# A change to a kernel

A Trainium2 kernel in raw Bass. Each change is traced through the code before it is run; then its result is given, and at the end why.

## The inputs

From the reference program:

~~~python
kernel_name = 'mk_gnn_resnorm_d2_gnn_r32_6c0a6a'
~~~

The reference program's inputs, by name, type and shape:

~~~text
x: float32 [3125, 128]
src: int32 [50000]
dst: int32 [50000]
edge_weight: float32 [50000]
L0_gnn_W_msg: float32 [128, 128]
L0_gnn_b_msg: float32 [128]
L0_gnn_W_ih: float32 [384, 128]
L0_gnn_W_hh: float32 [384, 128]
L0_gnn_b_ih: float32 [384]
L0_gnn_b_hh: float32 [384]
L1_gnn_We0: float32 [256, 128]
L1_gnn_be0: float32 [128]
L1_gnn_Wn0: float32 [256, 128]
L1_gnn_bn0: float32 [128]
L1_gnn_We1: float32 [384, 128]
L1_gnn_be1: float32 [128]
L1_gnn_Wn1: float32 [256, 128]
L1_gnn_bn1: float32 [128]
L1_gnn_We2: float32 [384, 128]
L1_gnn_be2: float32 [128]
L1_gnn_Wn2: float32 [256, 128]
L1_gnn_bn2: float32 [128]
~~~

## The kernel

This version passes the check below. Parts that the changes do not touch are left out, as marked.

~~~python
from contextlib import ExitStack
import concourse.bass as bass
from concourse import mybir
F32 = mybir.dt.float32
BF16 = mybir.dt.bfloat16
F16 = mybir.dt.float16
I32 = mybir.dt.int32
U32 = mybir.dt.uint32
ALU = mybir.AluOpType
ACT = mybir.ActivationFunctionType
AXIS_X = mybir.AxisListType.X
P = 128
NODES = 3125
EDGES = 50000
D = 128
GRU_STEPS = 5
EPS = 1e-5
WINDOWS = -(-NODES // P)
# ... lines 19 to 36 stand in the diff
    def on(self, ins):
        self.n += 1
        ins.then_inc(self.sem, 1)
        return self.base + self.n
def build(nc, x, xT, src, dst, edge_weight, W_msgT, b_msg, W_ihT, W_hhT, b_ih, b_hh,
          We0, be0, Wn0, bn0, We1, be1, Wn1, bn1, We2, be2, Wn2, bn2, out, debug=None):
    ctx = ExitStack()
    with ctx:
        psum = ctx.enter_context(nc.psum_tensor("psum", [P, 8, CHUNK], F32))
        def sb(name, shape, dt):
            return ctx.enter_context(nc.sbuf_tensor(name, shape, dt))
        keep = {
            "ident": sb("ident", [P, P], F32),
# ... lines 50 to 56 stand in the diff
        dst_rows = nc.dram_tensor("dst_rows", (STEPS * P,), BF16, kind="Internal").ap()
        tables = [nc.dram_tensor(f"{name}_table", (P, STEPS), dt, kind="Internal").ap()
                  for name, dt in (("src", I32), ("dst", F32), ("weight", F32))]
# ... lines 60 to 69 stand in the diff
                ("largest", [P, 3]))}
            step_tables(nc, src, dst, edge_weight, (xT, W_msgT, b_msg, W_ihT, W_hhT, b_ih, b_hh),
# ... lines 72 to 78 stand in the diff
            gated_steps(nc, psum, keep, hT, params, adj)
            if debug:
                debug("h5", nc, {"hT": hT})
        x1 = sb("x1", [P, WINDOWS, D], F32)
        add_and_norm(nc, "_0", x1, x, None, psum, keep, hT)
        if debug:
            debug("x1", nc, {"hT": hT})
        edge_layers(nc, ((We0, be0, Wn0, bn0), (We1, be1, Wn1, bn1), (We2, be2, Wn2, bn2)),
                    psum, keep, hT, dst_rows, tables, debug)
        add_and_norm(nc, "_1", x1, None, out, psum, keep, hT)
def clear_semaphores(nc):
    used = sorted(int(n) for n in nc.released_uncleared_semaphores)
    with nc.Block() as block:
        @block.sync
        def _(sp):
            start = 0
            for i in range(1, len(used) + 1):
                if i == len(used) or used[i] != used[i - 1] + 1:
                    sp.sem_clear(range(used[start], used[i - 1] + 1))
                    start = i
def step_tables(nc, src, dst, edge_weight, l0_inputs, psum, keep, hT, params, dst_rows, tables):
    xT, W_msgT, b_msg, W_ihT, W_hhT, b_ih, b_hh = l0_inputs
    with ExitStack() as ctx:
        def sb(name, shape, dt):
            return ctx.enter_context(nc.sbuf_tensor(name, shape, dt))
        def sem(name):
            return ctx.enter_context(nc.semaphore(name))
        W = WINDOWS
        whole = EDGES // P
        rest = EDGES - whole * P
        q_full = whole // P
        q_rows = whole - q_full * P
        raw = {n: sb(f"raw_{n}", [P, TCH, P], dt) for n, dt in
# ... lines 112 to 147 stand in the diff
        block = ctx.enter_context(nc.Block())
        @block.gpsimd
        def _(pool):
# ... lines 151 to 161 stand in the diff
            def after(ins):
# ... lines 163 to 296 stand in the diff
            for n, dram in (("dst", dst), ("src", src), ("weight", edge_weight)):
                full = dram[0:q_full * P * P].rearrange("(q r p) -> r q p", p=P, r=P)
                sp.dma_start(raw[n][:, 0:q_full, :], full).then_inc(edges_in[n], 16)
                part = dram[q_full * P * P:whole * P].rearrange("(r p) -> r p", p=P)
                sp.dma_start(raw[n][0:q_rows, q_full, :], part).then_inc(edges_in[n], 16)
                tail = dram[whole * P:EDGES].rearrange("(r p) -> r p", r=1)
                sp.dma_start(raw[n][q_rows:q_rows + 1, q_full, 0:rest], tail).then_inc(edges_in[n], 16)
            sp.dma_start(hT[:, 0:NODES], xT).then_inc(loads, 16)
            for name, dram in (("w_msg", W_msgT), ("w_ih", W_ihT), ("w_hh", W_hhT)):
                sp.dma_start(params[name][:], dram).then_inc(loads, 16)
            sp.dma_start(params["b_rep"][:], b_msg.rearrange("(a n) -> a n", a=1)
                         .broadcast_to([P, D])).then_inc(loads, 16)
# ... lines 309 to 311 left out
            sp.wait_ge(vec, done["tables"])
            for name, made in zip(tables, (src_e, dst_e, weight_e)):
                sp.dma_start(name, made[:]).then_inc(tables_out, 16)
            sp.wait_ge(vec, done["dst_t"])
            for q in range(TCH):
                n = min(P, STEPS - q * P)
                sp.dma_start(dst_rows[q * P * P:(q * P + n) * P].rearrange("(r p) -> r p", p=P),
                             dst_t[0:n, q, :]).then_inc(tables_out, 16)
            sp.wait_ge(tables_out, 16 * (TCH + 3))
            sp.wait_ge(loads, 7 * 16)
def build_adjacency(nc, psum, keep, adj):
    with ExitStack() as ctx:
        def sb(name, shape, dt):
# ... lines 325 to 426 stand in the diff
    return range(4 * g, min(4 * g + 4, WINDOWS))
def gated_steps(nc, psum, keep, hT, params, adj):
    with ExitStack() as ctx:
        def sb(name, shape, dt):
            return ctx.enter_context(nc.sbuf_tensor(name, shape, dt))
        def sem(name):
            return ctx.enter_context(nc.semaphore(name))
# ... lines 434 to 440 stand in the diff
        limits = sb("limits", [P, 3], F32)
        scales = sb("scales", [P, 2], F32)
        w_msg, w_ih, w_hh, b_rep, b_i, b_h = (
            params[k] for k in ("w_msg", "w_ih", "w_hh", "b_rep", "b_i", "b_h"))
        setup = sem("l0_setup")
        limit = sem("limit")
        messages = sem("messages")
        scaled = sem("scaled")
        high = sem("high")
# ... lines 450 to 459 left out
        M_BANKS, AGG_BANK = (0, 1, 2), 3
        R_BANK, Z_BANK, IN_BANK, HN_BANK = 4, 5, 6, 7
        AHEAD = len(M_BANKS)
        EARLY = 5
        EXPONENT, TOP, TWICE = 0x7F800000, float((127 + 127 + 14) << 23), float((127 + 127) << 23)
        at = {}
        block = ctx.enter_context(nc.Block())
        @block.vector
        def _(dve):
            m = Marks(setup)
            def after(ins):
                dve.wait_ge(setup, m.on(ins))
            m.on(nc.vector.tensor_tensor(b_rz[:], b_i[:, 0:2], b_h[:, 0:2], ALU.add))
            dve.wait_ge(limit, 1)
            after(nc.vector.tensor_reduce(of_all[:], psum[0:3, R_BANK, 0:P], AXIS_X, ALU.max))
            at["spread3"] = m.on(nc.vector.tensor_scalar(spread3[:], keep["ident"][0:3, 0:3], of_all[:, 0:1],
                                                         None, ALU.mult))
            dve.wait_ge(limit, 2)
            after(nc.vector.tensor_copy(limits[:], psum[:, Z_BANK, 0:3]))
            after(nc.vector.tensor_scalar(limits[:, 0:1], limits[:, 0:1], 1.0, float(D), ALU.max, ALU.mult))
            after(nc.vector.scalar_tensor_tensor(out=limits[:, 0:1], in0=limits[:, 0:1],
                                                 scalar=limits[:, 1:2], in1=limits[:, 2:3],
                                                 op0=ALU.mult, op1=ALU.add))
            after(nc.vector.tensor_scalar(limits[:, 0:1], limits[:, 0:1], 1e-30, None, ALU.max))
            bits = scales[:].bitcast(I32)
            after(nc.vector.tensor_scalar(bits[:, 1:2], limits[:, 0:1].bitcast(I32), EXPONENT, None,
# ... lines 486 to 490 left out
            dve.sem_inc(h_new, CHUNKS)
            def scale(s, g):
                k = len(group_tiles(g))
                dve.wait_ge(messages, s * CHUNKS + g + 1)
                nc.vector.scalar_tensor_tensor(
# ... lines 496 to 498 left out
                    op0=ALU.mult, op1=ALU.add).then_inc(scaled, 1)
            def split(s, g):
                k = len(group_tiles(g))
                dve.wait_ge(high, s * CHUNKS + g + 1)
                nc.vector.tensor_tensor(parts[:, 4 * g:4 * g + k, 1, :],
                                        scaled_m[:, g % 2, 0:k * P].rearrange("p (t d) -> p t d", d=P),
                                        parts[:, 4 * g:4 * g + k, 0, :], ALU.subtract).then_inc(low, 1)
# ... lines 506 to 515 left out
            def gate(at, cols, n_cols):
                h_c = hT[:, cols]
                first = at * 3 - 3
                dve.wait_ge(r_on, at)
                nc.vector.scalar_tensor_tensor(
                    out=n[:, 0:n_cols], in0=psum[:, HN_BANK, 0:n_cols], scalar=b_h[:, 2:3],
                    in1=r[:, 0:n_cols], op0=ALU.add, op1=ALU.mult).then_inc(inner, 1)
                dve.wait_ge(inner, first + 1)
                nc.vector.tensor_tensor(n[:, 0:n_cols], psum[:, IN_BANK, 0:n_cols], n[:, 0:n_cols],
                                        ALU.add).then_inc(n_pre, 1)
                dve.wait_ge(n_on, at)
                nc.vector.tensor_tensor(r[:, 0:n_cols], h_c, n[:, 0:n_cols],
                                        ALU.subtract).then_inc(inner, 1)
                dve.wait_ge(inner, first + 2)
                dve.wait_ge(z_on, at)
                nc.vector.tensor_tensor(r[:, 0:n_cols], r[:, 0:n_cols], z[:, 0:n_cols],
                                        ALU.mult).then_inc(inner, 1)
                dve.wait_ge(inner, first + 3)
                nc.vector.tensor_tensor(h_c, r[:, 0:n_cols], n[:, 0:n_cols],
                                        ALU.add).then_inc(h_new, 1)
                dve.wait_ge(h_new, at + CHUNKS)
# ... lines 537 to 553 left out
        def _(pe):
            def make_messages(s, g):
# ... lines 556 to 558 left out
                for i, t in enumerate(group_tiles(g)):
                    mm = nc.tensor.matmul(psum[:, M_BANKS[g % AHEAD], i * P:(i + 1) * P],
                                          hT[:, t * P:(t + 1) * P], w_msg[:], start=True, stop=True)
                mm.then_inc(messages, 1)
            def sum_over(cols, n_cols, windows):
                for w in windows:
                    for part in range(2):
                        mm = nc.tensor.matmul(psum[:, AGG_BANK, 0:n_cols], parts[:, w, part, :],
# ... lines 567 to 569 left out
            def sum_chunk(at, cols, n_cols):
                pe.wait_ge(agg_out, at - 1)
                sum_over(cols, n_cols, range(WINDOWS)).then_inc(summed, 1)
            def gate_products(at, slot, cols, n_cols):
                pe.wait_ge(h_new, at + CHUNKS - 1)
# ... lines 575 to 577 left out
                pe.wait_ge(agg_out, at)
                for bank, g, alone in ((R_BANK, 0, False), (Z_BANK, 1, False), (IN_BANK, 2, True)):
                    mm = nc.tensor.matmul(psum[:, bank, 0:n_cols], w_ih[:, g * D:(g + 1) * D],
                                          agg[:, slot, 0:n_cols], start=alone, stop=True)
                mm.then_inc(gates, 1)
            nc.tensor.transpose(psum[0:3, R_BANK, 0:P], params["largest"][:], keep["ident"][:]).then_inc(limit, 1)
            pe.wait_ge(setup, at["spread3"])
            nc.tensor.matmul(psum[:, Z_BANK, 0:3], keep["ones"][0:3, :], spread3[:],
                             start=True, stop=True).then_inc(limit, 1)
            def sum_groups(s, groups, to_make):
                for g in groups:
                    pe.wait_ge(low, s * CHUNKS + g + 1)
                    mm = sum_over(slice(0, CHUNK), CHUNK, group_tiles(g))
# ... lines 591 to 619 left out
        def _(act):
# ... lines 621 to 668 left out
def add_and_norm(nc, tag, v, base, result, psum, keep, hT):
    with ExitStack() as ctx:
        def sb(name, shape, dt):
            return ctx.enter_context(nc.sbuf_tensor(name + tag, shape, dt))
        def sem(name):
            return ctx.enter_context(nc.semaphore(name + tag))
        BATCHES = (range(0, 1), range(1, 3), range(3, 5), range(5, 7))
        stats = sb("stats", [P, WINDOWS, 6], F32)
        moments = sb("moments", [P, WINDOWS, 2], F32)
        spread = sb("spread", [P, WINDOWS], F32)
# ... lines 679 to 681 left out
        vec = sem("vec_n")
# ... lines 683 to 687 left out
        full = WINDOWS - 1
        at = {}
        def tiles(batch):
# ... lines 691 to 697 left out
        block = ctx.enter_context(nc.Block())
        @block.sync
        def _(sp):
            if base is not None:
                for b, batch in enumerate(BATCHES):
                    for to, dram in parts(base, batch):
                        if b == len(BATCHES) - 1:
                            sp.wait_ge(cleared, 1)
                        sp.dma_start(to, dram).then_inc(base_in[b], 16)
            if result is not None:
                n = 0
                for batch in BATCHES:
                    sp.wait_ge(scaled, tiles(batch)[-1] + 1)
                    for rows, dram in parts(result, batch):
                        sp.dma_start(dram, rows).then_inc(stored, 16)
                        n += 16
                sp.wait_ge(stored, n)
        @block.tensor
        def _(pe):
            for g in range(CHUNKS):
                for i, t in enumerate(group_tiles(g)):
                    mm = nc.tensor.transpose(psum[:, g, i * P:(i + 1) * P], hT[:, t * P:(t + 1) * P],
                                             keep["ident"][:])
                mm.then_inc(turned, 1)
            if result is None:
                for g in range(CHUNKS):
                    pe.wait_ge(scaled, group_tiles(g)[-1] + 1)
                    for i, t in enumerate(group_tiles(g)):
                        mm = nc.tensor.transpose(psum[:, g, i * P:(i + 1) * P], v[:, t, :],
                                                 keep["ident"][:])
                    mm.then_inc(back, 1)
        @block.vector
        def _(dve):
# ... lines 731 to 758 left out
        def _(act):
            nc.scalar.preload_act_table(ACT.Sqrt)
            for b, batch in enumerate(BATCHES):
                ts = slice(tiles(batch)[0], tiles(batch)[-1] + 1)
                act.wait_ge(vec, at[b])
                nc.scalar.activation(spread[:, ts], spread[:, ts], ACT.Sqrt).then_inc(rooted, 1)
            if result is None:
                for g in range(CHUNKS):
                    n = chunk_width(g)
                    act.wait_ge(back, g + 1)
                    nc.scalar.activation(hT[:, g * CHUNK:g * CHUNK + n], psum[:, g, 0:n],
                                         ACT.Copy).then_inc(back_out, 1)
def edge_layers(nc, weights, psum, keep, hT, dst_rows, tables, debug):
    with ExitStack() as ctx:
        def sb(name, shape, dt):
            return ctx.enter_context(nc.sbuf_tensor(name, shape, dt))
# ... lines 775 to 778 left out
            "weight": sb("weight", [P, STEPS], F32),
# ... lines 780 to 810 left out
def node_stage(nc, tag, update, products, psum, hT, t, p_dram, loads=(), tables=None,
               dst_rows=None):
    with ExitStack() as ctx:
        def sb(name, shape, dt):
            return ctx.enter_context(nc.sbuf_tensor(name + tag, shape, dt))
        def sem(name):
            return ctx.enter_context(nc.semaphore(name + tag))
# ... lines 818 to 829 left out
        pairs = [range(a, min(a + 2, WINDOWS)) for a in range(0, WINDOWS, 2)] if products else []
# ... lines 831 to 833 left out
        def bank(i, half):
            k = len(pairs[i])
            return psum[:, i % P_BANKS, 0:k * 2 * D].rearrange("p (k h d) -> p k h d", k=k, h=2)[:, :, half, :]
        block = ctx.enter_context(nc.Block())
        @block.sync
        def _(sp):
# ... lines 840 to 859 left out
        def _(pool):
            if products:
                if update:
                    pool.wait_ge(updated, CHUNKS)
                nc.gpsimd.memset(t["agg_t"][:], 0.0).then_inc(made, 1)
            if tables is not None:
                pool.wait_ge(tabs, 48)
        @block.tensor
        def _(pe):
# ... lines 869 to 882 left out
            for i, pair in enumerate(pairs):
# ... lines 884 to 888 left out
                for k, w in enumerate(pair):
                    mm = nc.tensor.matmul(psum[:, i % P_BANKS, k * 2 * D:(k + 1) * 2 * D],
# ... lines 891 to 895 left out
        def _(act):
# ... lines 897 to 920 left out
        def _(dve):
# ... lines 922 to 942 left out
def edge_pass(nc, tag, Wc, psum, keep, t, is_first, p_dram, e_before, e_after, next_loads):
    with ExitStack() as ctx:
        def sb(name, shape, dt):
            return ctx.enter_context(nc.sbuf_tensor(name + tag, shape, dt))
        def sem(name):
            return ctx.enter_context(nc.semaphore(name + tag))
        WIDE = QUAD * P
        ROWS, BEFORE, AFTER = 8, 4, 3
        AT_ONCE = 4
        w_c = sb("w_c", [P, D], F32)
        rows = sb("rows", [P, ROWS, WIDE], F32)
        before = sb("before", [P, BEFORE, WIDE], F32)
        after = sb("after", [P, AFTER, WIDE], F32)
# ... lines 956 to 963 left out
        spread = sem("spread")
# ... lines 965 to 972 left out
        def windows_of(q, engine):
            n = min(AT_ONCE, QUADS - q) * QUAD
            _, windows = nc.values_load_multi_w_load_instructions(
# ... lines 976 to 978 left out
        block = ctx.enter_context(nc.Block())
        @block.gpsimd
        def _(pool):
            for q in range(QUADS):
                if q >= ROWS:
                    pool.wait_ge(summed, q - ROWS + 1)
                for m in range(QUAD):
                    s = q * QUAD + m
                    nc.gpsimd.indirect_dma_start(
                        out=rows[:, q % ROWS, m * D:(m + 1) * D], out_offset=None, in_=p_dram,
                        in_offset=bass.IndirectOffsetOnAxis(ap=t["src_i"][:, s:s + 1].bitcast(U32), axis=0),
                    ).then_inc(rows_in[q % ROWS], 16)
# ... lines 991 to 1061 left out
        def _(act):
            nc.scalar.preload_act_table(ACT.Relu)
            def relu(q):
                e = rows[:, q % ROWS, :]
                act.wait_ge(added, q + 1)
                nc.scalar.activation(e, e, ACT.Relu).then_inc(e_on, 1)
            def take(q):
                act.wait_ge(e_turned, q + 1)
                if q >= AFTER:
                    act.wait_ge(stored[q % AFTER], 16 * (q // AFTER))
                nc.scalar.activation(after[:, q % AFTER, :], psum[:, T_BANKS[q % len(T_BANKS)], 0:WIDE],
                                     ACT.Copy).then_inc(after_on, 1)
            for q in range(QUADS):
                relu(q)
                if e_after is not None and q >= 1:
                    take(q - 1)
            if e_after is not None:
                take(QUADS - 1)
# ... lines 1080 to 1085 left out
                nc.vector.tensor_scalar(hot, hot, keep["lane_f"][:, 0:1], None, ALU.is_equal
                                        ).then_inc(hot_t_on, 1)
            def weighted_hot(q, m):
                s = q * QUAD + m
                nc.vector.tensor_scalar(hot_w[:, q % 2, m, :], keep["col_f"][:], t["dst_loc"][:, s:s + 1],
                                        t["weight"][:, s:s + 1], ALU.is_equal, ALU.mult).then_inc(hot_on, 1)
# ... lines 1092 to 1134 left out
    laid = []
    for name in _INS:
        a = np.asarray(inputs[name])
        laid.append((name, np.ascontiguousarray(a.T if name in _TRANSPOSED else a)))
# ... lines 1139 to 1149 left out
~~~

## The check

Each version is built for the chip and then run in the instruction-level simulator with its race detector on. The run must end, and the outputs must be finite and agree with the reference within bounds. A version can fail by a data race, a semaphore race, a deadlock, NaN or inf, wrong values, a read of memory that it has not written, or a refusal by the build. The simulator fills memory that was never written with NaN and refuses most reads of bytes that still belong to an earlier tile. The race detector takes semaphore waits and drains, with what follows from them, as order. Queue order serves between TensorE's matmuls and transposes, except in the row-tile case below; on another engine it does not order a compute instruction's write after an earlier compute instruction's read, whatever the distance. It also counts as data races, when nothing orders them, two engines on one PSUM bank and 32-partition quadrant, reads included; two matmuls from different row tiles of one tiling mode into one bank and quadrant; and two Pool instructions in which different Q7 cores both read or both write the same 16 partitions, the cores being counted from each operand's start partition. A wait on an engine's compute instruction covers its earlier compute instructions. Most reads of SBUF or PSUM bytes last written under another tensor's name are refused, padding included.

## Change 1, to the kernel above

~~~diff
--- before.py
+++ after.py
@@ -19,18 +19,22 @@
 PADDED = WINDOWS * P
 LAST = NODES - (WINDOWS - 1) * P
 TILES = -(-EDGES // P)
-EVAC_DVE = (1, 3, 5)
 TCH = 4
-GROUP = 2
-MAX_PAIRS = -(-(EDGES // P + 4 * WINDOWS) // GROUP)
+SPANS = 8
+SPAN = -(-NODES // SPANS)
+BAND = P // SPANS
+BANDS = -(-NODES // BAND)
+BAND_STEPS = EDGES // P + BANDS
+HOT_BATCH = 8
+BAND_ROOM = -(-BAND_STEPS // HOT_BATCH) * HOT_BATCH
+SPAN_MUL, SPAN_SHIFT = 1341, 19
 QUAD = 4
 QUADS = -(-(EDGES // P + WINDOWS) // QUAD)
 STEPS = QUADS * QUAD
 HOT_CHUNKS = (0, 8, 32, 64, QUADS)
 CHUNK = 512
 CHUNKS = -(-NODES // CHUNK)
-CENTER = NODES // 2
-NO_NODE = 100000.0
+NO_NODE = 4095
 class Marks:
     def __init__(self, sem, base=0):
         self.sem, self.base, self.n = sem, base, 0
@@ -50,7 +54,6 @@
             "ones": sb("ones", [P, P], F32),
             "lane_f": sb("lane_f", [P, 1], F32),
             "col_f": sb("col_f", [P, P], F32),
-            "pairs_i": sb("pairs_i", [1, WINDOWS, 3], I32),
             "win_i": sb("win_i", [1, STEPS], I32),
         }
         hT = sb("hT", [P, PADDED], F32)
@@ -60,10 +63,12 @@
         with ExitStack() as l0:
             def l0_sb(name, shape, dt):
                 return l0.enter_context(nc.sbuf_tensor(name, shape, dt))
-            for name in ("src_c", "dst_c"):
-                keep[name] = l0_sb(name, [P, STEPS], F32)
-            keep["node_room"] = l0_sb("node_h", [P, 3 * CHUNK * 2 + P], F16)
-            keep["node_h"] = keep["node_room"][:, 0:PADDED]
+            keep["band_i"] = l0_sb("band_i", [1, BAND_ROOM], I32)
+            keep["band_end"] = l0_sb("band_end", [1, BANDS], I32)
+            room = keep["gate_room"] = l0_sb("gate_room", [P, 3 * CHUNK], F32)
+            keep["place_f"] = room[:, 0:BAND_ROOM]
+            keep["key_h"] = room[:, BAND_ROOM:2 * BAND_ROOM].bitcast(F16)[:, 0:BAND_ROOM]
+            keep["span_h"] = room[:, 2 * BAND_ROOM:3 * CHUNK].bitcast(F16)[:, 0:SPAN]
             params = {name: l0_sb(name, shape, F32) for name, shape in (
                 ("w_msg", [P, D]), ("w_ih", [P, 3 * D]), ("w_hh", [P, 3 * D]),
                 ("b_rep", [P, D]), ("b_i", [P, 3]), ("b_h", [P, 3]),
@@ -72,7 +77,7 @@
                         psum, keep, hT, params, dst_rows, tables)
             if debug:
                 debug("tables", nc, keep)
-            adj = l0_sb("adj", [P, WINDOWS, NODES], F16)
+            adj = l0_sb("adj", [P, WINDOWS, SPANS * SPAN], F16)
             build_adjacency(nc, psum, keep, adj)
             if debug:
                 debug("adj", nc, {"adj": adj})
@@ -112,36 +117,38 @@
                (("dst", I32), ("src", I32), ("weight", F32))}
         rows = {"dst": sb("rows_dst", [P, TCH, P], F32), "src": sb("rows_src", [P, TCH, P], F32),
                 "weight": raw["weight"]}
-        dst_h = sb("dst_h", [P, TCH * P], F16)
-        counts = sb("counts", [P, W + 1], F32)
-        step_f = sb("step_f", [P, STEPS], F32)
+        rows["key"] = sb("rows_key", [P, TCH, P], F32)
+        rows["place"] = sb("rows_place", [P, TCH, P], F32)
+        span_i = sb("span_i", [P, TCH, P], I32)
+        HALF = BANDS // 2
+        OTHERS = W - 1
+        step_f = sb("step_f", [P, BAND_ROOM], F32)
+        step_i = sb("step_i", [P, BAND_ROOM], I32)
         lane_i = sb("lane_i", [P, 1], I32)
-        tri = sb("tri", [P, P], F32)
-        edge_i = sb("edge_i", [W, 2], I32)
-        edge_f = sb("edge_f", [W, 2], F32)
-        size_f = sb("size_f", [W, 1], F32)
-        size_i = sb("size_i", [W, 1], I32)
-        size_g = sb("size_g", [W, 1], F32)
-        bounds = sb("bounds", [W, 5], F32)
+        lane_q = sb("lane_q", [P, TCH], F32)
+        band_start = sb("band_start", [P, BANDS], F32)
+        full_below = sb("full_below", [P, TCH, BANDS], F32)
+        first_step = sb("first_step", [P, 3], F32)
+        reached = sb("reached", [P, 2, BAND_ROOM], F32)
+        reached_w = sb("reached_w", [P, STEPS], F32)
+        band_of = sb("band_of", [P, BAND_ROOM], F32)
+        band_tile = sb("band_tile", [P, BAND_ROOM], F32)
+        win_of = sb("win_of", [P, STEPS], F32)
+        win_tile = sb("win_tile", [P, STEPS], F32)
+        pick = sb("pick", [P, TCH, BAND_ROOM], F32)
+        pick_w = sb("pick_w", [P, TCH, STEPS], F32)
         src_e = sb("src_e", [P, STEPS], I32)
         dst_e = sb("dst_e", [P, STEPS], F32)
         weight_e = sb("weight_e", [P, STEPS], F32)
-        flags = sb("flags", [W, 2, STEPS], F32)
-        names = sb("names", [W, P], F32)
-        tile_of = sb("tile_of", [P, STEPS], F32)
-        lane_q = sb("lane_q", [P, TCH], F32)
-        pick = sb("pick", [P, TCH, STEPS], F32)
-        below = pick[:].rearrange("p q s -> p (q s)")[:, 0:TCH * P].bitcast(F16)[:, 0:TCH * P]
-        step_i = pick[:, TCH - 1, :].bitcast(I32)
         dst_t = sb("dst_t", [P, TCH, P], BF16)
         edges_in = {n: sem(f"{n}_in") for n in raw}
         padded = sem("padded")
         iotas = sem("iotas")
         vec = sem("vec")
-        small = sem("small")
+        counted = sem("counted")
+        spread = sem("spread_t")
         picked = sem("picked")
         turned = sem("turned")
-        raw_turned = sem("raw_turned")
         loads = sem("l0_loads")
         tables_out = sem("tables_out")
         done = {}
@@ -151,11 +158,13 @@
             nc.gpsimd.memset(raw["dst"][:, TCH - 1, :], int(NO_NODE)).then_inc(padded, 1)
             nc.gpsimd.memset(raw["src"][:, TCH - 1, :], 0).then_inc(padded, 1)
             nc.gpsimd.memset(raw["weight"][:, TCH - 1, :], 0.0).then_inc(padded, 1)
-            nc.gpsimd.iota(step_i, [[1, STEPS]], 0, 0).then_inc(iotas, 1)
+            nc.gpsimd.iota(step_i[:], [[1, BAND_ROOM]], 0, 0).then_inc(iotas, 1)
             nc.gpsimd.iota(lane_i[:], [[0, 1]], 0, 1).then_inc(iotas, 1)
             nc.gpsimd.memset(keep["ones"][:], 1.0).then_inc(iotas, 1)
-            nc.gpsimd.iota(keep["node_h"], [[1, PADDED]], -CENTER, 0,
+            nc.gpsimd.iota(keep["span_h"], [[1, SPAN]], 0, 0,
                            allow_small_or_imprecise_dtypes=True).then_inc(iotas, 1)
+        def over_banks(bank, n):
+            return psum[:, bank:bank + 2, :].rearrange("p b c -> p (b c)")[:, 0:n]
         @block.vector
         def _(dve):
             v = Marks(vec)
@@ -163,134 +172,136 @@
                 dve.wait_ge(vec, v.on(ins))
             dve.wait_ge(iotas, 3)
             v.on(nc.vector.memset(dst_t[:, TCH - 1, :], 0.0))
-            v.on(nc.vector.tensor_copy(step_f[:], step_i))
+            v.on(nc.vector.tensor_copy(step_f[:], step_i[:]))
             v.on(nc.vector.tensor_copy(keep["lane_f"][:], lane_i[:]))
-            v.on(nc.vector.memset(counts[:, 0:1], 0.0))
             after(nc.vector.tensor_copy(keep["col_f"][:], step_i[:, 0:P]))
             v.on(nc.vector.tensor_scalar(keep["ident"][:], keep["col_f"][:], keep["lane_f"][:, 0:1],
                                          None, ALU.is_equal))
-            v.on(nc.vector.tensor_scalar(tri[:], keep["col_f"][:], keep["lane_f"][:, 0:1],
-                                         None, ALU.is_gt))
-            v.on(nc.vector.tensor_scalar(names[:], keep["ones"][0:W, :], keep["lane_f"][0:W, 0:1],
-                                         None, ALU.mult))
             for q in range(TCH):
                 v.on(nc.vector.tensor_scalar(lane_q[:, q:q + 1], keep["lane_f"][:], float(q * P), None,
                                              ALU.add))
+            v.on(nc.vector.tensor_scalar(band_start[:], step_f[:, 1:1 + BANDS], float(BAND), None, ALU.mult))
             dve.wait_ge(edges_in["dst"], 48)
-            after(nc.vector.tensor_scalar(dst_h[:], raw["dst"][:].rearrange("p q c -> p (q c)"),
-                                          -float(CENTER), 2000.0, ALU.add, ALU.min))
-            for w in range(1, W + 1):
-                after(nc.vector.tensor_scalar(below, dst_h[:], float(w * P - CENTER), 0.0, ALU.is_lt,
-                                              ALU.add, accum_out=counts[:, w:w + 1]))
-            done["counts"] = v.n
+            after(nc.vector.tensor_copy(rows["dst"][:], raw["dst"][:]))
+            for q in range(TCH):
+                v.on(nc.vector.tensor_scalar(full_below[:, q, :], band_start[:],
+                                             rows["dst"][:, q, P - 1:P], None, ALU.is_gt))
+            done["full"] = v.n
             dve.wait_ge(edges_in["src"], 48)
-            v.on(nc.vector.tensor_copy(rows["src"][:], raw["src"][:]))
-            v.on(nc.vector.tensor_copy(rows["dst"][:], raw["dst"][:]))
-            dve.wait_ge(small, 1)
-            after(nc.vector.tensor_copy(edge_i[:], psum[0:W, 0, 0:2]))
-            after(nc.vector.tensor_scalar(edge_i[:], edge_i[:], P.bit_length() - 1, None,
-                                          ALU.logical_shift_right))
-            after(nc.vector.tensor_copy(edge_f[:], edge_i[:]))
-            after(nc.vector.tensor_tensor(size_f[:], edge_f[:, 1:2], edge_f[:, 0:1], ALU.subtract))
-            after(nc.vector.tensor_scalar(size_i[:], size_f[:], float(GROUP), float(2 * GROUP),
-                                          ALU.add, ALU.max))
-            after(nc.vector.tensor_scalar(size_i[:], size_i[:], GROUP.bit_length() - 1, None,
-                                          ALU.logical_shift_right))
-            v.on(nc.vector.tensor_copy(size_g[:], size_i[:]))
-            done["sizes"] = v.n
-            after(nc.vector.tensor_scalar(bounds[:, 0:2], edge_f[:], keep["lane_f"][0:W, 0:1], None, ALU.add))
-            after(nc.vector.tensor_scalar(bounds[:, 1:2], bounds[:, 1:2], 1.0, None, ALU.add))
-            v.on(nc.vector.tensor_scalar(flags[:, 0, :], step_f[0:W, :], bounds[:, 0:1], None, ALU.is_ge))
-            after(nc.vector.tensor_scalar(flags[:, 1, :], step_f[0:W, :], bounds[:, 1:2], None,
-                                          ALU.is_lt))
-            after(nc.vector.tensor_tensor(flags[:, 1, :], flags[:, 1, :], flags[:, 0, :], ALU.mult))
-            done["flags"] = v.n
-            dve.wait_ge(small, 2)
-            v.on(nc.vector.tensor_copy(bounds[:, 2:3], psum[0:W, 1, 0:1]))
-            v.on(nc.vector.tensor_tensor(bounds[:, 3:4], psum[0:W, 1, 0:1], size_g[:], ALU.add))
-            v.on(nc.vector.scalar_tensor_tensor(out=bounds[:, 4:5], in0=psum[0:W, 1, 0:1],
-                                                scalar=float(GROUP), in1=edge_f[:, 0:1],
-                                                op0=ALU.mult, op1=ALU.subtract))
-            done["pairs"] = v.n
-            dve.wait_ge(small, 3)
-            v.on(nc.vector.tensor_copy(keep["win_i"][:], psum[0:1, 3, 0:STEPS]))
-            after(nc.vector.scalar_tensor_tensor(out=tile_of[:], in0=psum[:, 3, 0:STEPS], scalar=-1.0,
+            after(nc.vector.tensor_scalar(span_i[:], raw["src"][:], float(SPAN_MUL), None, ALU.mult))
+            after(nc.vector.tensor_scalar(span_i[:], span_i[:], SPAN_SHIFT, None, ALU.logical_shift_right))
+            v.on(nc.vector.scalar_tensor_tensor(out=rows["place"][:], in0=span_i[:], scalar=-float(SPAN),
+                                                in1=raw["src"][:], op0=ALU.mult, op1=ALU.add))
+            v.on(nc.vector.scalar_tensor_tensor(out=rows["key"][:], in0=raw["dst"][:], scalar=float(SPANS),
+                                                in1=span_i[:], op0=ALU.mult, op1=ALU.add))
+            dve.wait_ge(counted, 1)
+            for i, n in ((0, HALF), (1, HALF), (2, OTHERS)):
+                v.on(nc.vector.tensor_scalar(first_step[0:n, i:i + 1], psum[0:n, 0, i:i + 1],
+                                             keep["lane_f"][0:n, 0:1], 1.0 + (HALF if i == 1 else 0),
+                                             ALU.add, ALU.add))
+            dve.wait_ge(vec, v.n)
+            for i in range(2):
+                v.on(nc.vector.tensor_scalar(reached[0:HALF, i, :], step_f[0:HALF, :],
+                                             first_step[0:HALF, i:i + 1], None, ALU.is_ge))
+            done["reached"] = v.n
+            v.on(nc.vector.tensor_scalar(reached_w[0:OTHERS, :], step_f[0:OTHERS, 0:STEPS],
+                                         first_step[0:OTHERS, 2:3], None, ALU.is_ge))
+            done["reached_w"] = v.n
+            v.on(nc.vector.tensor_tensor(keep["band_end"][:], psum[0:1, 0, 4:4 + BANDS],
+                                         step_f[0:1, 1:1 + BANDS], ALU.add))
+            dve.wait_ge(spread, 1)
+            after(nc.vector.scalar_tensor_tensor(out=band_tile[:], in0=over_banks(1, BAND_ROOM), scalar=-1.0,
                                                  in1=step_f[:], op0=ALU.mult, op1=ALU.add))
             for q in range(TCH):
-                v.on(nc.vector.tensor_scalar(pick[:, q, :], tile_of[:], lane_q[:, q:q + 1], None,
+                v.on(nc.vector.tensor_scalar(pick[:, q, :], band_tile[:], lane_q[:, q:q + 1], None,
                                              ALU.is_equal))
             done["pick"] = v.n
-            dve.wait_ge(vec, v.n)
-            after(nc.vector.tensor_copy(tile_of[:], psum[:, 3, 0:STEPS]))
-            dve.wait_ge(small, 4)
-            for i in range(3):
-                v.on(nc.vector.tensor_copy(keep["pairs_i"][:, :, i], psum[0:1, 2, i * W:(i + 1) * W]))
+            v.on(nc.vector.tensor_copy(band_of[:], over_banks(1, BAND_ROOM)))
+            v.on(nc.vector.tensor_scalar(keep["band_i"][:], over_banks(1, BAND_ROOM)[0:1, :], 1.0, None,
+                                         ALU.add))
+            dve.wait_ge(spread, 2)
+            after(nc.vector.scalar_tensor_tensor(out=win_tile[:], in0=psum[:, 3, 0:STEPS], scalar=-1.0,
+                                                 in1=step_f[:, 0:STEPS], op0=ALU.mult, op1=ALU.add))
+            for q in range(TCH):
+                v.on(nc.vector.tensor_scalar(pick_w[:, q, :], win_tile[:], lane_q[:, q:q + 1], None,
+                                             ALU.is_equal))
+            done["pick_w"] = v.n
+            v.on(nc.vector.tensor_copy(win_of[:], psum[:, 3, 0:STEPS]))
+            v.on(nc.vector.tensor_copy(keep["win_i"][:], psum[0:1, 3, 0:STEPS]))
+            v.on(nc.vector.tensor_copy(rows["src"][:], raw["src"][:]))
+            done["rows"] = v.n
+            dve.wait_ge(picked, 1)
+            v.on(nc.vector.scalar_tensor_tensor(out=keep["key_h"], in0=band_of[:], scalar=-float(P),
+                                                in1=over_banks(4, BAND_ROOM), op0=ALU.mult, op1=ALU.add))
+            done["key"] = v.n
+            dve.wait_ge(picked, 2)
+            v.on(nc.vector.tensor_copy(keep["place_f"][:, 0:BAND_STEPS], over_banks(6, BAND_STEPS)))
+            done["place"] = v.n
             dve.wait_ge(loads, 7 * 16)
             v.on(nc.vector.memset(hT[:, NODES:PADDED], 0.0))
             for i, of in enumerate((hT[:, 0:NODES], params["w_msg"][:], params["b_rep"][:])):
                 v.on(nc.vector.tensor_reduce(params["largest"][:, i:i + 1], of, AXIS_X, ALU.max,
                                              apply_absolute_value=True))
-            dve.wait_ge(picked, 1)
+            dve.wait_ge(picked, 3)
             after(nc.vector.scalar_tensor_tensor(
-                out=dst_e[:], in0=tile_of[:], scalar=-float(P), in1=psum[:, 5, 0:STEPS],
+                out=dst_e[:], in0=win_of[:], scalar=-float(P), in1=psum[:, 4, 0:STEPS],
                 op0=ALU.mult, op1=ALU.add))
             done["dst_e"] = v.n
-            dve.wait_ge(picked, 2)
-            v.on(nc.vector.tensor_copy(src_e[:], psum[:, 6, 0:STEPS]))
-            dve.wait_ge(picked, 3)
-            v.on(nc.vector.tensor_copy(weight_e[:], psum[:, 7, 0:STEPS]))
+            dve.wait_ge(picked, 4)
+            v.on(nc.vector.tensor_copy(src_e[:], psum[:, 5, 0:STEPS]))
+            dve.wait_ge(picked, 5)
+            v.on(nc.vector.tensor_copy(weight_e[:], psum[:, 6, 0:STEPS]))
             done["tables"] = v.n
             for q in range(TCH):
                 n_q = min(P, STEPS - q * P)
                 dve.wait_ge(turned, q + 1)
                 v.on(nc.vector.tensor_copy(dst_t[0:n_q, q, :], psum[0:n_q, q, 0:P]))
             done["dst_t"] = v.n
-            for i, name in enumerate(("src_c", "dst_c")):
-                dve.wait_ge(raw_turned, i + 1)
-                v.on(nc.vector.tensor_scalar(keep[name][:], psum[:, 4 - 4 * i, 0:STEPS], -float(CENTER), None,
-                                             ALU.add))
         @block.tensor
         def _(pe):
             ones = keep["ones"]
-            pe.wait_ge(vec, done["counts"])
+            def over_tiles(out, lhsT, rhs):
+                for q in range(TCH):
+                    mm = nc.tensor.matmul(out, lhsT(q), rhs(q), start=(q == 0), stop=(q == TCH - 1))
+                return mm
+            pe.wait_ge(vec, done["full"])
             pe.wait_ge(iotas, 3)
-            nc.tensor.matmul(psum[0:W, 0, 0:1], counts[:, 0:W], ones[:, 0:1], start=True, stop=True)
-            nc.tensor.matmul(psum[0:W, 0, 1:2], counts[:, 1:W + 1], ones[:, 0:1],
-                             start=True, stop=True).then_inc(small, 1)
-            pe.wait_ge(vec, done["sizes"])
-            nc.tensor.matmul(psum[0:W, 1, 0:1], tri[0:W, 0:W], size_g[:],
-                             start=True, stop=True).then_inc(small, 1)
-            pe.wait_ge(vec, done["flags"])
-            nc.tensor.matmul(psum[:, 3, 0:STEPS], names[:], flags[:, 1, :],
-                             start=True, stop=True).then_inc(small, 1)
-            pe.wait_ge(vec, done["pairs"])
-            for i in range(3):
-                mm = nc.tensor.matmul(psum[0:1, 2, i * W:(i + 1) * W], bounds[:, 2 + i:3 + i],
-                                      keep["ident"][0:W, 0:W], start=True, stop=True)
-            mm.then_inc(small, 1)
-            for q in range(TCH):
-                n = min(P, STEPS - q * P)
-                mm = nc.tensor.transpose(psum[:, 4, q * P:q * P + n], rows["src"][0:n, q, :],
-                                         keep["ident"][0:n, 0:n])
-            mm.then_inc(raw_turned, 1)
+            for i in range(2):
+                over_tiles(psum[0:HALF, 0, i:i + 1], lambda q: full_below[:, q, i * HALF:(i + 1) * HALF],
+                           lambda q: ones[:, 0:1])
+            over_tiles(psum[0:OTHERS, 0, 2:3], lambda q: full_below[:, q, SPANS - 1:BANDS - 1:SPANS],
+                       lambda q: ones[:, 0:1])
+            over_tiles(psum[0:1, 0, 4:4 + BANDS], lambda q: ones[:, 0:1],
+                       lambda q: full_below[:, q, :]).then_inc(counted, 1)
+            pe.wait_ge(vec, done["reached"])
+            for b, (a, n) in enumerate(((0, CHUNK), (CHUNK, BAND_ROOM - CHUNK))):
+                for i in range(2):
+                    mm = nc.tensor.matmul(psum[:, 1 + b, 0:n], ones[0:HALF, :], reached[0:HALF, i, a:a + n],
+                                          start=(i == 0), stop=(i == 1))
+            mm.then_inc(spread, 1)
+            pe.wait_ge(vec, done["reached_w"])
+            nc.tensor.matmul(psum[:, 3, 0:STEPS], ones[0:OTHERS, :], reached_w[0:OTHERS, :],
+                             start=True, stop=True).then_inc(spread, 1)
             pe.wait_ge(vec, done["pick"])
+            for bank, name in ((4, "key"), (6, "place")):
+                for b, (a, n) in enumerate(((0, CHUNK), (CHUNK, BAND_ROOM - CHUNK))):
+                    mm = over_tiles(psum[:, bank + b, 0:n], lambda q: rows[name][:, q, :],
+                                    lambda q: pick[:, q, a:a + n])
+                mm.then_inc(picked, 1)
+            pe.wait_ge(vec, done["rows"])
             pe.wait_ge(edges_in["weight"], 48)
-            for b, name in ((5, "dst"), (6, "src"), (7, "weight")):
-                for q in range(TCH):
-                    mm = nc.tensor.matmul(psum[:, b, 0:STEPS], rows[name][:, q, :], pick[:, q, :],
-                                          start=(q == 0), stop=(q == TCH - 1))
-                mm.then_inc(picked, 1)
+            for bank, name in ((4, "dst"), (5, "src"), (6, "weight")):
+                if bank == 4:
+                    pe.wait_ge(vec, done["key"])
+                if bank == 6:
+                    pe.wait_ge(vec, done["place"])
+                over_tiles(psum[:, bank, 0:STEPS], lambda q: rows[name][:, q, :],
+                           lambda q: pick_w[:, q, :]).then_inc(picked, 1)
             pe.wait_ge(vec, done["dst_e"])
             for q in range(TCH):
                 n = min(P, STEPS - q * P)
                 nc.tensor.transpose(psum[0:n, q, 0:P], dst_e[:, q * P:q * P + n],
                                     keep["ident"][:]).then_inc(turned, 1)
-            pe.wait_ge(vec, done["dst_t"])
-            for q in range(TCH):
-                n = min(P, STEPS - q * P)
-                mm = nc.tensor.transpose(psum[:, 0, q * P:q * P + n], rows["dst"][0:n, q, :],
-                                         keep["ident"][0:n, 0:n])
-            mm.then_inc(raw_turned, 1)
         @block.sync
         def _(sp):
             sp.wait_ge(padded, 3)
@@ -325,102 +336,88 @@
             return ctx.enter_context(nc.sbuf_tensor(name, shape, dt))
         def sem(name):
             return ctx.enter_context(nc.semaphore(name))
-        node_h, src_c, dst_c = keep["node_h"], keep["src_c"], keep["dst_c"]
-        src_hot = sb("src_hot", [P, 2, NODES], F16)
-        dst_hot = sb("dst_hot", [P, 2, P], F16)
-        HALF = CHUNKS // 2 * CHUNK
-        hot = sem("hot")
-        half_used = sem("half_used")
-        used = sem("used")
-        act_out = sem("act_out")
-        dve_out = sem("dve_out")
-        def width(c):
-            return min(CHUNK, NODES - c * CHUNK)
-        act_banks = [c for c in range(CHUNKS) if c not in EVAC_DVE]
+        MOVES, BATCHES, STAGES, BANKS, AT_ONCE = 8, 2, 4, 8, 14
+        span_h, key_h, place_f = keep["span_h"], keep["key_h"], keep["place_f"]
+        src_hot = sb("src_hot", [P, MOVES, SPAN], F16)
+        dst_hot = sb("dst_hot", [P, BATCHES, HOT_BATCH, P], F16)
+        stage = sb("stage", [P, STAGES, SPAN], F16)
+        zeros = sb("zeros", [P, SPAN], F32)
+        zeroed = sem("zeroed")
+        src_on = sem("src_on")
+        dst_on = sem("dst_on")
+        counted = sem("counted_a")
+        free = sem("bank_free")
+        staged = sem("staged")
+        laid = [sem(f"laid{i}") for i in range(STAGES)]
         block = ctx.enter_context(nc.Block())
-        def window_pairs(w, engine):
-            _, (first, end) = nc.values_load_multi_w_load_instructions(
-                keep["pairs_i"][0:1, w if isinstance(w, int) else bass.ds(w, 1), 0:2],
-                engines=(engine,), min_val=0, max_val=MAX_PAIRS)
-            return first, end
-        def pairs_and_tiles(w):
-            first, end = window_pairs(w, mybir.EngineType.DVE)
-            skipped = nc.values_load(keep["pairs_i"][0:1, w if isinstance(w, int) else bass.ds(w, 1), 2:3],
-                                     engines=(mybir.EngineType.DVE,), min_val=0, max_val=GROUP * MAX_PAIRS)
-            return first, end, skipped
+        @block.gpsimd
+        def _(pool):
+            nc.gpsimd.memset(zeros[:], 0.0).then_inc(zeroed, 1)
+            pool.wait_ge(zeroed, 1)
+            last = (BANDS - 1) % SPANS * BAND + BAND
+            nc.gpsimd.memset(adj[last:P, WINDOWS - 1, :], 0.0).then_inc(zeroed, 1)
         @block.vector
         def _(dve):
-            dve.sem_inc(half_used, 2)
-            dve.sem_inc(used, 2)
-            def one_hots(pair, skipped, w):
-                tile = nc.s_assert_within(
-                    pair * GROUP - skipped, 0, STEPS - GROUP,
-                    skip_runtime_bounds_check_because="a window reads at most three tiles past its last")
-                for j in range(2):
-                    k = bass.ds(tile + j, 1)
-                    dve.wait_ge(half_used, pair * 2 + j + 1)
-                    nc.vector.tensor_scalar(src_hot[:, j, 0:HALF], node_h[:, 0:HALF], src_c[:, k],
-                                            None, ALU.is_equal).then_inc(hot, 1)
-                    dve.wait_ge(used, pair * 2 + j + 1)
-                    nc.vector.tensor_scalar(dst_hot[:, j, :], node_h[:, w * P:(w + 1) * P] if isinstance(w, int)
-                                            else node_h[:, bass.ds(w * P, P)], dst_c[:, k], None,
-                                            ALU.is_equal).then_inc(hot, 1)
-                    nc.vector.tensor_scalar(src_hot[:, j, HALF:NODES], node_h[:, HALF:NODES],
-                                            src_c[:, k], None, ALU.is_equal).then_inc(hot, 1)
-            def rest_of(first, end, skipped, w):
-                with dve.Fori(first + 1, end) as pair:
-                    one_hots(pair, skipped, w)
-            def take(w, end):
-                dve.wait_ge(used, end * 2 + 2)
-                for c in EVAC_DVE:
-                    nc.vector.tensor_copy(adj[:, w, c * CHUNK:c * CHUNK + width(c)],
-                                          psum[:, c, 0:width(c)]).then_inc(dve_out, 1)
-            first, _, skipped = pairs_and_tiles(0)
-            one_hots(first, skipped, 0)
-            with dve.Fori(0, WINDOWS - 1) as w:
-                first, end, skipped = pairs_and_tiles(w)
-                rest_of(first, end, skipped, w)
-                first, _, skipped = pairs_and_tiles(w + 1)
-                one_hots(first, skipped, w + 1)
-                take(bass.ds(w, 1), end)
-            first, end, skipped = pairs_and_tiles(WINDOWS - 1)
-            rest_of(first, end, skipped, WINDOWS - 1)
-            take(WINDOWS - 1, end)
+            for s in range(BAND_STEPS):
+                if s % HOT_BATCH == 0:
+                    b = s // HOT_BATCH
+                    if b >= BATCHES:
+                        dve.wait_ge(counted, (b - BATCHES + 1) * HOT_BATCH)
+                    nc.vector.tensor_tensor(
+                        dst_hot[:, b % BATCHES, :, :],
+                        span_h[:, 0:P].unsqueeze(1).broadcast_to([P, HOT_BATCH, P]),
+                        key_h[:, s:s + HOT_BATCH].unsqueeze(2).broadcast_to([P, HOT_BATCH, P]),
+                        ALU.is_equal).then_inc(dst_on, 1)
+                if s >= MOVES:
+                    dve.wait_ge(counted, s - MOVES + 1)
+                nc.vector.tensor_scalar(src_hot[:, s % MOVES, :], span_h, place_f[:, s:s + 1], None,
+                                        ALU.is_equal).then_inc(src_on, 1)
+        @block.tensor
+        def _(pe):
+            for s in range(BAND_STEPS):
+                if s % AT_ONCE == 0:
+                    n = min(AT_ONCE, BAND_STEPS - s)
+                    _, values = nc.values_load_multi_w_load_instructions(
+                        keep["band_i"][0:1, s:s + n], engines=(mybir.EngineType.PE,),
+                        min_val=1, max_val=BANDS,
+                        skip_runtime_bounds_check_because="a band's number is a sum over the bands after the first")
+                nth = values[s % AT_ONCE]
+                bank = nc.s_assert_within(nth & (BANKS - 1), 0, BANKS - 1,
+                                          skip_runtime_bounds_check_because="three bits of the band's number")
+                pe.wait_ge(dst_on, s // HOT_BATCH + 1)
+                pe.wait_ge(src_on, s + 1)
+                pe.wait_ge(free, nth & 255)
+                nc.tensor.matmul(psum[:, bass.ds(bank, 1), 0:SPAN],
+                                 dst_hot[:, s // HOT_BATCH % BATCHES, s % HOT_BATCH, :],
+                                 src_hot[:, s % MOVES, :], start=False, stop=False,
+                                 skip_group_check=True).then_inc(counted, 1)
         @block.scalar
         def _(act):
             nc.scalar.preload_act_table(ACT.Copy)
-            with act.Fori(0, WINDOWS) as w:
-                _, end = window_pairs(w, mybir.EngineType.Activation)
-                act.wait_ge(used, end * 2 + 2)
-                for c in act_banks:
-                    nc.scalar.copy(adj[:, bass.ds(w, 1), c * CHUNK:c * CHUNK + width(c)],
-                                   psum[:, c, 0:width(c)]).then_inc(act_out, 1)
-        @block.tensor
-        def _(pe):
-            pe.sem_inc(act_out, len(act_banks))
-            pe.sem_inc(dve_out, len(EVAC_DVE))
-            def multiply(pair, w=None):
-                for j in range(2):
-                    pe.wait_ge(hot, pair * 6 + 3 * j + 2)
-                    for c in range(CHUNKS):
-                        if c * CHUNK == HALF:
-                            pe.wait_ge(hot, pair * 6 + 3 * j + 3)
-                        start = w is not None and j == 0
-                        if start and c in EVAC_DVE:
-                            pe.wait_ge(dve_out, w * len(EVAC_DVE) + EVAC_DVE.index(c) + 1)
-                        elif start:
-                            pe.wait_ge(act_out, w * len(act_banks) + act_banks.index(c) + 1)
-                        mm = nc.tensor.matmul(psum[:, c, 0:width(c)], dst_hot[:, j, :],
-                                              src_hot[:, j, c * CHUNK:c * CHUNK + width(c)],
-                                              start=start, stop=False, skip_group_check=True)
-                        if (c + 1) * CHUNK == HALF:
-                            mm.then_inc(half_used, 1)
-                    mm.then_inc(used, 1)
-            with pe.Fori(0, WINDOWS) as w:
-                first, end = window_pairs(w, mybir.EngineType.PE)
-                multiply(first, w)
-                with pe.Fori(first + 1, end) as pair:
-                    multiply(pair)
+            act.wait_ge(zeroed, 1)
+            for b in range(BANKS):
+                nc.scalar.copy(psum[:, b, 0:SPAN], zeros[:]).then_inc(free, 1)
+            for g in range(BANDS):
+                if g % AT_ONCE == 0:
+                    _, ends = nc.values_load_multi_w_load_instructions(
+                        keep["band_end"][0:1, g:g + AT_ONCE], engines=(mybir.EngineType.Activation,),
+                        min_val=1, max_val=BAND_STEPS)
+                act.wait_ge(counted, ends[g % AT_ONCE])
+                if g >= STAGES:
+                    act.wait_ge(laid[g % STAGES], 16 * (g // STAGES))
+                nc.scalar.copy(stage[:, g % STAGES, :], psum[:, (g + 1) % BANKS, 0:SPAN]).then_inc(staged, 1)
+                if g + BANKS < BANDS:
+                    nc.scalar.copy(psum[:, (g + 1) % BANKS, 0:SPAN], zeros[:]).then_inc(free, 1)
+        @block.sync
+        def _(sp):
+            for g in range(BANDS):
+                a = g % SPANS * BAND
+                sp.wait_ge(staged, g + 1)
+                sp.dma_start(adj[a:a + BAND, g // SPANS, :].rearrange("d (a b) -> d a b", a=SPANS),
+                             stage[:, g % STAGES, :]).then_inc(laid[g % STAGES], 16)
+            for i in range(STAGES):
+                sp.wait_ge(laid[i], 16 * len(range(i, BANDS, STAGES)))
+            sp.wait_ge(zeroed, 2)
 def chunk_width(c):
     return min(CHUNK, NODES - c * CHUNK)
 def group_tiles(g):
@@ -434,7 +431,7 @@
         parts = sb("parts", [P, WINDOWS, 2, P], F16)
         scaled_m = sb("scaled_m", [P, 2, CHUNK], F32)
         agg = sb("agg", [P, 2, CHUNK], F32)
-        r, z, n = (keep["node_room"][:].bitcast(F32)[:, i * CHUNK:(i + 1) * CHUNK] for i in range(3))
+        r, z, n = (keep["gate_room"][:, i * CHUNK:(i + 1) * CHUNK] for i in range(3))
         b_rz = sb("b_rz", [P, 2], F32)
         of_all = sb("of_all", [3, 1], F32)
         spread3 = sb("spread3", [3, 3], F32)
~~~

### Trace

1. Hunks in order.
- Constants: SPANS=8, SPAN=391, BAND=16, BANDS=196, BAND_STEPS=390+196=586, BAND_ROOM=592, NO_NODE=4095.
- `keep`: `pairs_i` goes; `band_i`, `band_end` and `gate_room` (1536 F32, holding `place_f`, `key_h`, `span_h`) come.
- `adj` becomes [P, 25, 3128].
- `step_tables`: new tiles; semaphores `counted`, `spread_t`; PSUM banks 0 to 7.
- `build_adjacency`: rewritten around 196 bands, 8 banks, semaphores `free`, `counted_a`, `staged`, `laid0..3`, `zeroed`, and DMAs into `adj`.
- `gated_steps`: r, z, n come from `gate_room`.

2. Band numbering. `full_below[..., b]` is `(b+1)*16 > last dst of the tile`. For b=195 the threshold is 3136, which counts the 390 whole tiles. The partial tile ends in padding 4095 and is not counted. `band_end[195]` = 390+196 = 586, equal to BAND_STEPS. Each `first_step` is at least 1, so at step 0 `band_of`=0 and `band_i`=1. For s<586 `band_i` lies in 1..196. The window tables take indices 7, 15, ..., 191, which is 24 entries and equals OTHERS. These counts close.

3. Can the span arithmetic be wrong? 390*1341=522990 is below 2^19=524288, and 391*1341=524331 is above it. For the k-th border the slack is 43k, at most 301, below 1341. The largest product is 3124*1341=4189284, below 2^24, so fp32 is exact. `key_h` holds values between -25088 and 32760, inside fp16 range. A key outside 0..127 cannot round into that range, since 128 is representable and negatives stay negative. Closed.

4. PSUM use in `step_tables`. PE writes bank 0, then banks 1 and 2 after `done["reached"]`, then bank 3. DVE reads bank 0 for `band_end` while PE writes banks 1 and 2. `key` fills 4 and 5, `place` fills 6 and 7. Reuse of 4 and 5 waits on `done["key"]`, and bank 6 on `done["place"]`. Transposes into 0 to 3 wait on `done["dst_e"]`, which follows the reads of those banks. The 592 columns are bank 1 whole plus 80 of bank 2, both written. No collision here.

5. DVE reads in `step_tables`. Is `band_of` ordered before the `key_h` operation? The `after(...)` for `win_tile` waits on a count covering it. `win_of` is read at `dst_e`, behind `picked`>=3, which PE raises only after `done["rows"]`. `span_i` is shifted in place after a wait. Closed.

6. Space. `gated_steps` is the largest phase that holds `adj`. The new `adj`, `gate_room`, `band_i` and `band_end` total 156400+6144+2368+784=165696 bytes. The old `adj`, `node_h`, `src_c`, `dst_c` and `pairs_i` were 156250+6400+3328+300=166278. That phase shrinks. In `build_adjacency` the local tiles are 6256+4096+3128+1564=15044 bytes, below the 20992 and more of `parts`, `scaled_m` and `agg`. Closed.

7. Accumulation in `build_adjacency`. Every matmul has `start=False` onto zeros written by ScalarE. The Trainium skill's PSUM page says that on trn2 a region zeroed first, with no `first_mm`, gives the same answer whether the bits are set or clear. That holds only if each bank is zeroed before its band's first matmul, so the handshake decides.

8. Band g has nth=g+1 and uses bank `nth & 7`=(g+1)%8. ACT reads `psum[:, (g + 1) % BANKS, 0:SPAN]`, the same bank. In steady state, zeroing after band g' brings `free` to 9+g'. Band g'+8 waits for g'+9. That matches, for example g'=92: `free`=101, and band 100 waits for 101. `free` ends at 8+188=196.

9. First trips. ACT runs `for b in range(BANKS): nc.scalar.copy(psum[:, b, 0:SPAN], zeros[:]).then_inc(free, 1)`. `free`=1 therefore says only that bank 0 is zeroed. Step 0 on PE has nth=1 and bank 1, with `pe.wait_ge(free, nth & 255)` asking for 1. Bank 1 is zeroed by the second copy, which raises `free` to 2. Is there another order? `dst_on` and `src_on` come from DVE, which waits only on `counted`, raised by PE. Nothing connects the second ACT copy to the first matmul. Bands 0 to 6 all have this off-by-one. Band 7 uses bank 0 and is safe. The ACT write and the PE write of bank 1 are unordered: a data race and a same-bank conflict.

10. ACT evacuation. For each g it issues `nc.scalar.copy(stage[:, g % STAGES, :], psum[:, (g + 1) % BANKS, 0:SPAN]).then_inc(staged, 1)`. While `g + BANKS < BANDS`, the next instruction is `nc.scalar.copy(psum[:, (g + 1) % BANKS, 0:SPAN], zeros[:]).then_inc(free, 1)`. The second writes the bank the first reads. ACT has no wait on `staged` between them; only SP waits on it. The check does not let ACT queue order cover a write after an earlier read. This pair is unordered for g=0..187. It is a second data race, independent of step 9.

11. Remaining places. `src_hot` slot reuse waits on `counted`>=s-7, and `dst_hot` batch reuse on `(b - 1) * 8`. `stage` reuse waits on `laid[g % 4]`>=16*(g//4), with 49 DMAs per slot. The last band is at a=48, so rows 64..127 of window 24 come from the Pool memset, and SP waits for `zeroed`>=2. ACT waits for `counted`>=`band_end[g]`, the last being 586, and PE issues 586 increments. No deadlock: PE needs band g-8 to be evacuated, which needs only finished steps and DMAs.

12. The DMA destination is [16, 8, 391] with dim 0 over partitions and later dims inside the row, legal by the skill's SBUF rule. The source is [128, 391] in the same element order and count. Whether the builder objects to the differing shape is not shown by the lines; no finding is drawn.

13. Weighing. Tables, indices and space hold. Two orders are missing in `build_adjacency`. Step 9 is met first, at PE's first matmul against ACT's zeroing of bank 1. Step 10 follows at the first evacuation, on every schedule. Wrong values could follow from a wiped bank, but the race detector should stop the run earlier. The forecast is a data race.

Verdict before the run: it fails with a data race (chance of passing: 4 in 100).

### Result

The version failed with a data race.

~~~text
PsumBankConflict: PSUM bank conflict (core 0): PE WRITE(psum) and the earlier Activation WRITE(psum) both use PSUM bank 1, partitions 0-31, and nothing orders them: the earlier instruction is Activation instruction #2 and engine PE is only synchronized with Activation instructions through #1.
Prior Instruction I-10992 : ACT TensorCopy out=[dt.float32@psum_set+512:[[4096, 128], [1, 391]]] in=[dt.float32@zeros_set:[[391, 128], [1, 391]]]  update:S[bank_free]++1
Current Instruction I-1611 :  PE Matmult out=[dt.float32@psum_set:R[PE_tmp_1609][[4096, 128], [1, 391]]] in=[dt.float16@src_hot_set:[[3128, 128], [1, 391]], dt.float16@dst_hot_set:[[2048, 128], [1, 128]]] start_tensor_calc=False stop_tensor_calc=False tile_size=(128, 128) tile_position=(0, 0)  update:S[counted_a]++1
~~~

## Trying a fix

Step 9: Activation #2 is the copy zeroing bank 1 (`update:S[bank_free]++1`), while PE's `free` wait of 1 covers only #1, which zeroes bank 0. The zeroing must start at bank 1. Step 10's unordered read and overwrite in ACT needs a `staged` wait as well.

~~~diff
--- before.py
+++ after.py
@@ -397,5 +397,5 @@
             act.wait_ge(zeroed, 1)
             for b in range(BANKS):
-                nc.scalar.copy(psum[:, b, 0:SPAN], zeros[:]).then_inc(free, 1)
+                nc.scalar.copy(psum[:, (b + 1) % BANKS, 0:SPAN], zeros[:]).then_inc(free, 1)
             for g in range(BANDS):
                 if g % AT_ONCE == 0:
@@ -408,4 +408,5 @@
                 nc.scalar.copy(stage[:, g % STAGES, :], psum[:, (g + 1) % BANKS, 0:SPAN]).then_inc(staged, 1)
                 if g + BANKS < BANDS:
+                    act.wait_ge(staged, g + 1)
                     nc.scalar.copy(psum[:, (g + 1) % BANKS, 0:SPAN], zeros[:]).then_inc(free, 1)
         @block.sync
~~~

The k-th first copy now zeroes bank k mod 8, so `free` at g+1 covers band g on its first trip, as it already does later. The wait for `staged` at g+1 orders each evacuating read before the zeroing. It waits on an increment already issued by ACT, so no deadlock follows, and no space is added. The main risk is a later fault that the early stop hid, perhaps in left-out lines. Chance of passing: 85 in 100.

The patched version passed the check.

The run confirms that the two hunks together remove the conflict on bank 1 and that the check finds no further fault behind it; the patched version was not run on a chip. The rotated zeroing cures that fault. The `staged` wait was not tested alone, so its need rests on the check's rule. No run shows whether a chip needs it. The band scheme stays whole.

## Why change 1 failed

The rule is the check's: two engines on one PSUM bank and quadrant need an order between them, and a count orders only the copies that it has counted. For the second pair the rule is that ACT's queue order does not cover a write after an earlier read. Before the change there was no zeroing: a window's first matmul used `start=True` behind a wait that, from the second window on, covered that bank's own evacuation.

The Trainium skill's PSUM page describes the same conflict in hardware. A chip is exposed too: overlapping writes raise `PSUM_COLLISION` and a ScalarE write is mostly dropped, while a late zeroing would wipe a partial sum. Whether timing would bring that about is not run.

The trace in hindsight. The forecast was right, and step 9 decided it. Step 8's count of the later trips holds. Step 10's second fault is not shown by any run: the first stopped earlier, and the patched version has the wait in place. Its pass also settles step 12's open doubt about the differing DMA shapes, as far as the build and simulator go. That doubt stayed open because the builder's rule was not printed.

To carry over. When a change has one engine prepare a ring of banks and a consumer index it by a number of its own, check for the first trips which bank each semaphore value announces, as well as the steady state. Where an engine other than TensorE reads bytes and then overwrites them, look for a wait or a drain, or what follows from one, that orders the two.
